# A change to a kernel

A Trainium2 kernel in raw Bass. Each change is traced through the code before it is run; then its result is given, and at the end why.

## The inputs

From the reference program:

~~~python
kernel_name = 'mk_prb_d1_jaxref_r8_9037d1'
_drawn_inputs = setup_inputs
def setup_inputs(seed: int=0):
    np.random.seed(seed)
    _w = jnp.asarray
    def _L0_attn_setup():
        import jax, jax.numpy as jnp
        import numpy as np
        EMBED_DIM = 128
        NUM_HEADS = 16
        HEAD_DIM = EMBED_DIM // NUM_HEADS
        BATCH = 2
        SEQ = 256
        NEG_INF = float('-inf')
        key = jax.random.key(seed)
        k1, k2, k3, k4, k5 = jax.random.split(key, 5)
        return {'query': jax.random.normal(k1, (BATCH, SEQ, EMBED_DIM), dtype=jnp.float32), 'key': jax.random.normal(k2, (BATCH, SEQ, EMBED_DIM), dtype=jnp.float32), 'value': jax.random.normal(k3, (BATCH, SEQ, EMBED_DIM), dtype=jnp.float32), 'in_proj_weight': jax.random.normal(k4, (3 * EMBED_DIM, EMBED_DIM), dtype=jnp.float32) * (1.0 / np.sqrt(EMBED_DIM)), 'out_proj_weight': jax.random.normal(k5, (EMBED_DIM, EMBED_DIM), dtype=jnp.float32) * (1.0 / np.sqrt(EMBED_DIM))}
    _L0_attn_in = _L0_attn_setup()
    def _L0_ffn_setup():
        import jax, jax.numpy as jnp
        import numpy as np
        H, I, E_ROUTED, TOP_K = (128, 352, 7, 2)
        B, S = (4, 256)
        def _expert(h, g, u, d):
            return jnp.einsum('...i,hi->...h', jax.nn.silu(h @ g.T) * (h @ u.T), d)
        key = jax.random.key(seed)
        ks = jax.random.split(key, 10)
        sc = 0.02
        return {'x': jax.random.normal(ks[0], (B, S, H), dtype=jnp.float32), 'sg': jax.random.normal(ks[1], (I, H), dtype=jnp.float32) * sc, 'su': jax.random.normal(ks[2], (I, H), dtype=jnp.float32) * sc, 'sd': jax.random.normal(ks[3], (H, I), dtype=jnp.float32) * sc, 'rg': jax.random.normal(ks[4], (E_ROUTED, I, H), dtype=jnp.float32) * sc, 'ru': jax.random.normal(ks[5], (E_ROUTED, I, H), dtype=jnp.float32) * sc, 'rd': jax.random.normal(ks[6], (E_ROUTED, H, I), dtype=jnp.float32) * sc, 'wr': jax.random.normal(ks[7], (E_ROUTED, H), dtype=jnp.float32) * sc, 'rb': jnp.zeros((E_ROUTED,), dtype=jnp.float32)}
    _L0_ffn_in = _L0_ffn_setup()
    _d = {'L0_attn_query': _L0_attn_in['query'], 'L0_attn_key': _L0_attn_in['key'], 'L0_attn_value': _L0_attn_in['value'], 'L0_attn_in_proj_weight': _L0_attn_in['in_proj_weight'], 'L0_attn_out_proj_weight': _L0_attn_in['out_proj_weight'], 'L0_ffn_sg': _L0_ffn_in['sg'], 'L0_ffn_su': _L0_ffn_in['su'], 'L0_ffn_sd': _L0_ffn_in['sd'], 'L0_ffn_rg': _L0_ffn_in['rg'], 'L0_ffn_ru': _L0_ffn_in['ru'], 'L0_ffn_rd': _L0_ffn_in['rd'], 'L0_ffn_wr': _L0_ffn_in['wr'], 'L0_ffn_rb': _L0_ffn_in['rb']}
    _x0 = _d['L0_attn_query']
    _d['L0_attn_query'] = jax.random.normal(jax.random.fold_in(jax.random.key(seed), 1), (16, 256, 128), dtype=_x0.dtype)
    del _x0
    return _d
def setup_inputs(seed=0):
    import zlib
    import numpy as np
    out = dict(_drawn_inputs(seed))
    spreads = {'L0_ffn_rb': (0.0, 0.8)}
    factors = {'L0_ffn_sg': 5.812,
     'L0_ffn_su': 5.644,
     'L0_ffn_sd': 5.678,
     'L0_ffn_rg': 8.0,
     'L0_ffn_ru': 8.0,
     'L0_ffn_rd': 8.0,
     'L0_ffn_wr': 8.0}
    for name, (base, spread) in spreads.items():
        noise = np.random.default_rng([zlib.crc32(name.encode()), seed]).standard_normal(out[name].shape)
        drawn = base * np.exp(spread * noise) if base else spread * noise
        out[name] = jnp.asarray(drawn.astype(out[name].dtype))
    for name, factor in factors.items():
        out[name] = (out[name] * factor).astype(out[name].dtype)
    return out
~~~

## The kernel

This version passes the check below. Parts that the changes do not touch are left out, as marked.

~~~python
from contextlib import ExitStack
import numpy as np
import concourse.bass as bass
from concourse import mybir
F32 = mybir.dt.float32
F32R = mybir.dt.float32r
BF16 = mybir.dt.bfloat16
I32 = mybir.dt.int32
U32 = mybir.dt.uint32
ALU = mybir.AluOpType
ACT = mybir.ActivationFunctionType
AX = mybir.AxisListType
NB, SEQ, EMB = 16, 256, 128
HEADS, HD = 16, 8
QUADS = 4
NQ = NB * QUADS
TILES = NB * SEQ // 128
EXPERTS, INNER = 8, 352
ROUTED, TOPK = EXPERTS - 1, 2
TS = 512
NR = (TOPK * NB * SEQ + ROUTED * (TS - 1)) // TS
NSH = NB * SEQ // TS
NT = NR + NSH
SUB = TS // 128
MT = 3
# ... lines 26 to 32 left out
WB = 3 * 128
# ... lines 34 to 37 left out
GROUP = 4
NG = TILES // GROUP
NK = 6
ROW = EMB + 2
NXG, NYS = 7, 4
R_MAX = 24
NEG = -1e30
SCALE = float(HD) ** -0.5
EPS = 1e-5
C_ID, C_MASK, C_LT, C_ONE, C_THR, C_IDX, C_TRI = 0, 128, 256, 384, 388, 396, 396 + NR
# ... lines 48 to 55 stand in the diff
    c[:, C_ID:C_ID + 128] = np.eye(128)
    c[:, C_MASK:C_MASK + 128] = np.where(p[:, None] >= p[None, :], 0.0, NEG)
    c[:, C_LT:C_LT + 128] = p[:, None] < p[None, :]
    c[:, C_ONE] = p % HD < 2
    c[:, C_THR:C_THR + 8] = TS * np.arange(8)
    c[:, C_IDX:C_IDX + NR] = np.arange(NR)
    c[:, C_TRI:C_TRI + ROUTED * ROUTED] = np.tril(np.ones((ROUTED, ROUTED))).reshape(-1)
    t = np.arange(TILES)
    c[:, C_ROW:C_ROW + TILES] = t // SUB * TS + SUB * p[:, None] + t % SUB
    return c
def expert_loads(e):
# ... lines 67 to 69 left out
    parts = [(t, c, 128)]
# ... lines 71 to 74 left out
def build(nc, x_d, small_d, rb_d, w_d, const_d, out_d):
    with ExitStack() as ctx:
        def sb(name, shape, dt=F32):
            return ctx.enter_context(nc.sbuf_tensor("sb_" + name, shape, dt))
# ... lines 79 to 87 left out
        ident_r = sb("ident_r", [128, 128], F32R)
# ... lines 89 to 93 left out
        ident = const[:, C_ID:C_ID + 128]
        wd = nc.dram_tensor("wd", (EXPERTS * 128, 2 * WC), F32).ap()
        xs_d = nc.dram_tensor("xs", (NR * TS, ROW), F32).ap()
        ys_d = nc.dram_tensor("ys", (TOPK * NB * SEQ, EMB), F32).ap()
        qk_d = nc.dram_tensor("qk", (4 * HEADS * 32, 512), F32).ap()
        work = sb("work", [128, 5120])
        ring = sb("ring", [128, 5120], F32R)
        P = [work[:, 1536 * k:1536 * k + 1536] for k in range(2)]
        v_sb = [work[:, 3072 + 1024 * k:4096 + 1024 * k].rearrange("p (s h c) -> p s h c", s=2, h=HEADS)
                for k in range(2)]
        qk4 = [ring[:, 512 * k:512 * k + 512] for k in range(NK)]
# ... lines 105 to 117 stand in the diff
        lt_b = sb("lt_b", [128, 128], BF16)
        ones_b = sb("ones_b", [128, 128], BF16)
        stats = sb("stats", [128, TILES, 6])
        mv = sb("mv", [128, TILES, 2])
# ... lines 122 to 127 stand in the diff
        blocks = [buf.rearrange("p (t m c) -> p t m c", t=MT, m=3) for buf in stage]
        rt_buf = sb("rt_buf", [128, 7, 8 * TILES])
# ... lines 130 to 138 left out
        xg = [xn_flat[:, SUB * ROW * k:SUB * ROW * (k + 1)].rearrange("p (j e) -> p j e", j=SUB) for k in range(NXG)]
# ... lines 140 to 145 left out
        hh, hl, oh, xth, xtl, ol = [fr[2 * k:2 * k + 2] for k in range(6)]
        yg = [[v_all[:, 16 + 8 * a + SUB * k:16 + 8 * a + SUB * k + SUB, :] for k in range(TOPK)] for a in range(2)]
# ... lines 148 to 162 stand in the diff
        s_sml = sem("s_sml")
        s_cst = sem("s_cst")
        s_rb = sem("s_rb")
# ... lines 166 to 172 stand in the diff
        s = {n: sem("s_" + n) for n in names.split()}
        s_qk = [sem(f"s_qk{k}") for k in range(NK)]
# ... lines 175 to 188 left out
        STEPS = range(-12, NQ + 3)
        FRONT = {0: range(-12, -8), 2: range(-8, -4), 5: [-4], 7: [-3], 9: [-2], 11: [-1]}
        REST = range(0, NQ + 3)
# ... lines 192 to 198 stand in the diff
        def isq(n):
            return 0 <= n < NQ
# ... lines 201 to 207 stand in the diff
            for k in range(NG):
                part = slice(GROUP * k, GROUP * k + GROUP)
                sp.dma_start(x_sb[:, part, :], x_v[:, part, :]).then_inc(s_in[k], 16)
                if k == 0:
                    sp.dma_start(const[:, :], const_d).then_inc(s_cst, 16)
                    sp.dma_start(small[:, :], small_d).then_inc(s_sml, 16)
            sp.dma_start(rb[:, :], rb_d.partition_broadcast(128)).then_inc(s_rb, 16)
            def load_expert(e):
                if e >= 2:
                    sp.wait_ge(s["wsp"], e - 1)
                else:
                    sp.wait_ge(s["stz"], e + 1)
                whole, parts, _ = expert_loads(e)
                sp.dma_start(blocks[e % 2][:, 0:2, :, :], w_v[:, whole:whole + 2, :, :]).then_inc(s_wld[e % 2], 16)
                for t, a, z in parts:
                    sp.dma_start(blocks[e % 2][:, 2, 0:2, a:z], w_v[:, t, 0:2, a:z]).then_inc(s_wld[e % 2], 16)
                    sp.dma_start(blocks[e % 2][a:z, 2, 2, :], w_v[a:z, t, 2, :]).then_inc(s_wld[e % 2], 16)
            def store_expert(e):
                sp.wait_ge(s["wsp"], e + 1)
                sp.dma_start(wd[128 * e:128 * e + 128, :], wb[e % 3][:, :].bitcast(F32)).then_inc(s_wd[e % 3], 16)
            def heads_rows(b, r, a, z):
                rows = qk_d[b % 4 * 512:b % 4 * 512 + 512, a:z]
                return rows.rearrange("(g x) c -> g x c", x=32)[:, HD * r:HD * r + HD, :]
            sp.wait_ge(s["kzero"], 1)
            sp.wait_ge(s["kone"], 1)
            for b in range(4):
                sp.dma_start(heads_rows(b, 3, 0, 512), qk_f[:, :]).then_inc(s_one, 16)
            for n in STEPS:
                b, j = quad(n)
                if j == 2 and isb(b + 3):
# ... lines 238 to 244 stand in the diff
                                         src[:, a:z].bitcast(F32)).then_inc(s_qd, 16)
                if isq(n + NK):
# ... lines 247 to 253 stand in the diff
                    sp.dma_start(qk4[m % NK].bitcast(F32), qk_d[row:row + 128, :]).then_inc(s_qk[m % NK], 16)
                if (n + 4) % 3 == 0 and 0 <= (n + 4) // 3 < EXPERTS:
# ... lines 256 to 267 stand in the diff
                if i >= 3:
                    sp.wait_ge(s["dn"], MT * (i - 2))
                if i < NR:
                    e = sp.value_load(etab[0:1, i:i + 1], min_val=0, max_val=ROUTED - 1)
                    rows = wd[bass.ds(e * 128, 128), :]
                else:
                    rows = wd[ROUTED * 128:EXPERTS * 128, :]
                sp.dma_start(wb[i % 3][:, :].bitcast(F32), rows).then_inc(s_wb[i % 3], 16)
            def load_tokens(i):
                if i >= NR:
                    return
                if i >= NXG:
                    k = i - NXG
                    sp.wait_ge(s_ys[k % NYS], SUB * 16 * (k // NYS + 1))
                sp.dma_start(xg[i % NXG], xs_d[TS * i:TS * i + TS, :].rearrange("(p j) e -> p j e", j=SUB))\
                    .then_inc(s_xg[i % NXG], 16)
            def load_results(c):
                if c >= NSH:
                    return
                if c >= 2:
                    sp.wait_ge(s["ob"], UPDATED[NSH + c - 2])
# ... lines 289 to 292 left out
            sp.wait_ge(s["tabs"], 1)
            for k in range(3):
                sp.wait_ge(s_wd[k], 16 * len(range(k, EXPERTS, 3)))
            load_weights(0)
            sp.wait_ge(s_disp, TOPK * TILES * 16)
            sp.wait_ge(s["lg"], NB)
# ... lines 299 to 305 left out
            for k in range(NYS):
                sp.wait_ge(s_ys[k], SUB * 16 * len(range(k, NR, NYS)))
            for c in range(2):
                load_results(c)
            for c in range(NSH):
                load_results(c + 2)
                sp.wait_ge(s["ob"], max(UPDATED[c], UPDATED[NSH + c]))
                sp.dma_start(out_v[:, SUB * c:SUB * c + SUB, :], x_sb[:, SUB * c:SUB * c + SUB, :]).then_inc(s["out"], 16)
            sp.wait_ge(s["out"], NSH * 16)
        @block.gpsimd
        def _(pool):
            pool.memset(qk_f[:, 0:256], 0.0).then_inc(s["kzero"], 1)
            pool.wait_ge(s_cst, 16)
# ... lines 319 to 324 stand in the diff
                    last = pool.tensor_scalar(xn_all[:, t, 0:EMB], x_sb[:, t, :], mv[:, t, 0:1], rstd[:, t:t + 1],
                                              ALU.subtract, ALU.mult)
                last.then_inc(s["xp"], 1)
            for k, buf in enumerate(v_sb):
# ... lines 329 to 335 stand in the diff
                if k == 0:
                    pool.wait_ge(s_wld[e % 2], LOADED[e])
                    if e >= 3:
                        pool.wait_ge(s_wd[e % 3], 16 * (e // 3))
                pool.tensor_copy(wb[e % 3][:, part], stage[e % 2][:, part]).then_inc(s["wcp"], 1)
                pool.wait_ge(s["wcp"], MT * e + k + 1)
                pool.tensor_tensor(wb[e % 3][:, low], stage[e % 2][:, part], wb[e % 3][:, part].bitcast(F32),
                                   ALU.subtract).then_inc(s["wlo"], 1)
# ... lines 344 to 346 left out
                _, _, (a, z) = expert_loads(min(e + 2, EXPERTS - 1))
# ... lines 348 to 351 left out
            def send(k, t):
                pool.indirect_dma_start(out=xs_d, out_offset=bass.IndirectOffsetOnAxis(ap=posu[:, k, t:t + 1], axis=0),
                                        in_=xn_all[:, t, :], in_offset=None).then_inc(s_disp, 16)
# ... lines 355 to 369 stand in the diff
                    pool.wait_ge(s["v1"], 2)
                    if b >= 2:
                        pool.wait_ge(s["PV"], 4 * (b - 1))
                    pool.tensor_copy(v_sb[b % 2][:, :, :, 0:HD],
                                     v_all[:, 2 * b:2 * b + 2, :].rearrange("p s (h d) -> p s h d", h=HEADS))\
                        .then_inc(s["va"], 1)
                if 0 <= n + 1 < MT * EXPERTS:
                    split_block((n + 1) // MT, (n + 1) % MT)
                for m in range(sent(n - 1), sent(n)):
# ... lines 379 to 385 stand in the diff
            def attention_low(c):
                pool.wait_ge(s["oh"], c + 1)
                if c >= 2:
                    pool.wait_ge(s["dn"], MT * (NR + c - 2) + 1)
                pool.tensor_tensor(ol[c % 2], o_all[:, c * TS:(c + 1) * TS], oh[c % 2].bitcast(F32),
                                   ALU.subtract).then_inc(s["ol"], 1)
            for i in range(NR):
# ... lines 393 to 395 left out
                for j in range(SUB):
# ... lines 397 to 410 left out
        def _(act):
# ... lines 412 to 415 left out
            def deviations(k):
                act.wait_ge(s["var"], 2 * k + 2)
                part = slice(GROUP * k, GROUP * k + GROUP)
                act.activation(std[:, part], mv[:, part, 1], ACT.Sqrt, bias=eps[:, 0:1]).then_inc(s_std, 1)
            def values(f):
                act.wait_ge(s["V"], f + 1)
                both = VB[f % 3].rearrange("p (t c) -> p t c", t=2)
# ... lines 423 to 449 stand in the diff
                if isq(n - 1):
                    act.wait_ge(s["PV"], n)
                    if isq(n + 2):
                        act.wait_ge(s["Mt"], n + 3)
# ... lines 454 to 464 stand in the diff
                if n == NQ - 1:
# ... lines 466 to 468 left out
            def high_tokens(f):
                act.wait_ge(s["xT"], f + 1)
                act.activation(xh_all[:, f * SEQ:(f + 1) * SEQ], TX[f % 3], ACT.Copy).then_inc(s["xh"], 1)
            high_tokens(0)
            for f in range(NB):
# ... lines 474 to 478 left out
                if f == 2 * NG - 4:
# ... lines 480 to 485 stand in the diff
                act.wait_ge(s["G"], u + 1)
# ... lines 487 to 489 left out
            def high(u):
# ... lines 491 to 493 left out
                act.activation(hh[u % 2], hf[u % 2], ACT.Copy).then_inc(s["hh"], 1)
            def tokens_high(i):
# ... lines 496 to 500 left out
                act.activation(xth[i % 2], XT, ACT.Copy).then_inc(s["xth"], 1)
            def result(i):
# ... lines 503 to 505 left out
                act.activation(ysb[i % 2], Y[i % 2], ACT.Copy).then_inc(s["Yc"], 1)
            act.wait_ge(s["PV"], NQ)
            tokens_high(0)
            for u in range(NT * MT + 3):
# ... lines 510 to 514 left out
                if m == 0 and NR <= i < NT:
# ... lines 516 to 518 left out
                    act.activation(oh[c % 2], o_all[:, c * TS:(c + 1) * TS], ACT.Copy).then_inc(s["oh"], 1)
# ... lines 520 to 524 left out
        def _(pe):
            def mm3(out, wh, wl, xh_, xl_, start, stop):
                pe.matmul(out, wh, xh_, start=start, stop=False, skip_group_check=True)
                pe.matmul(out, wh, xl_, start=False, stop=False, skip_group_check=True)
                return pe.matmul(out, wl, xh_, start=False, stop=stop, skip_group_check=True)
            def values(f):
# ... lines 531 to 533 left out
                for t in range(2):
                    cols = slice(f * SEQ + 128 * t, f * SEQ + 128 * t + 128)
                    for k, (lh, w) in enumerate(((xh_all, small_h), (xl_all, small_h), (xh_all, small_l))):
                        last = pe.matmul(VB[f % 3][:, 136 * t:136 * t + 136], lh[:, cols], w[:, S_V:S_R + 8],
                                         start=(t == 0 and k == 0), stop=(k == 2), skip_group_check=True)
# ... lines 539 to 546 stand in the diff
                    pe.wait_ge(s["lk"], b + 4)
                if j == 2 and isb(b - 1):
                    pe.wait_ge(s["oT"], b)
                if n in N_COUNT:
                    pe.wait_ge(s["cnt"], N_COUNT.index(n) + 1)
            def side(n):
# ... lines 553 to 559 stand in the diff
                    mm3(out, small_h[:, o:o + 128], small_l[:, o:o + 128], xh_all[:, cols], xl_all[:, cols],
                        True, True).then_inc(s["pk" if j else "pq"], 1)
# ... lines 562 to 568 stand in the diff
                    pe.wait_ge(s["onesb"], 1)
# ... lines 570 to 659 stand in the diff
                elif f % 2:
# ... lines 661 to 664 left out
                    pe.wait_ge(s["lg"], f - 2)
# ... lines 666 to 671 stand in the diff
            for f in range(NB):
                values(f)
                if f + 2 < NB:
                    tokens_across(f + 2)
# ... lines 676 to 689 stand in the diff
                k = min(i, NR) % 3
                return wb[k][:, 0:WC], wb[k][:, WC:2 * WC]
            def tokens(i):
# ... lines 693 to 695 left out
                return xh_all[:, c * TS:(c + 1) * TS], xl_all[:, c * TS:(c + 1) * TS]
            def gate_up(u):
# ... lines 698 to 706 left out
                for o, k, ev in ((U, 1, "U"), (G, 0, "G")):
                    cols = slice(WB * m + 128 * k, WB * m + 128 * k + 128)
                    mm3(o[u % 2], wh[:, cols], wl[:, cols], *tokens(i), True, True).then_inc(s[ev], 1)
            def down(u):
# ... lines 711 to 722 left out
                cols = slice(WB * m + 256, WB * m + 384)
                last = mm3(y, wh[:, cols], wl[:, cols], hh[u % 2], hl[u % 2], m == 0 and i < NR, m == MT - 1)
                last.then_inc(s["dn"], 1)
            def tokens_in(i):
# ... lines 727 to 731 left out
                for k in range(SUB):
                    last = pe.transpose(XT[:, 128 * k:128 * k + 128], xg[i % NXG][:, k, 0:EMB], ident)
                last.then_inc(s["xgT"], 1)
            def result_out(i):
# ... lines 736 to 741 left out
                for k in range(SUB):
                    last = pe.transpose(YT[:, 128 * k:128 * k + 128], ysb[i % 2][:, 128 * k:128 * k + 128], ident)
                last.then_inc(s["YT"], 1)
# ... lines 745 to 756 left out
        def _(dve):
            def statistics(k):
                part = range(GROUP * k, GROUP * k + GROUP)
                dve.wait_ge(s_in[k], 16)
                for t in part:
                    last = dve.bn_stats(stats[:, t, :], x_sb[:, t, :])
                last.then_inc(s["var"], 1)
                dve.wait_ge(s["var"], 2 * k + 1)
                for t in part:
                    last = dve.bn_aggr(mv[:, t, :], stats[:, t, :])
                last.then_inc(s["var"], 1)
            def normal(k):
                part = slice(GROUP * k, GROUP * k + GROUP)
# ... lines 770 to 773 left out
                for f in (2 * k, 2 * k + 1):
                    if f >= 4 and f % 2 == 0:
                        continue
                    for t in (2 * f, 2 * f + 1):
                        last = dve.tensor_scalar(xn_all[:, t, 0:EMB], x_sb[:, t, :], mv[:, t, 0:1], rstd[:, t:t + 1],
                                                 ALU.subtract, ALU.mult)
                    last.then_inc(s["xn"], 1)
            def routing():
                n = ROUTED
                cnt = 0
                def rt(ins):
# ... lines 785 to 802 left out
                for e in range(n):
                    ins = dve.memset(r_b[:, e, :], float(n - 1 - e))
# ... lines 805 to 840 left out
                total, tiles, ends, begins = [r_e[:, k, 0:n] for k in range(4)]
# ... lines 842 to 858 left out
                rt(dve.tensor_tensor(a, a, begins.unsqueeze(2).to_broadcast([128, n, TILES]), ALU.add))
                yield
                for k, m in enumerate((m_0, m_1)):
                    rt(dve.tensor_tensor(c, a, m[:, 0:n, :], ALU.mult))
# ... lines 863 to 868 left out
                rt(dve.tensor_tensor(past, const[:, C_IDX:C_IDX + NR].unsqueeze(2).to_broadcast([128, NR, n]),
                                     ends.unsqueeze(1).to_broadcast([128, NR, n]), ALU.is_ge))
                rt(dve.tensor_reduce(rt_buf[:, 4, 0:NR], past, AX.X, ALU.add))
# ... lines 872 to 908 stand in the diff
                    dve.wait_ge(s["T"], n - 1)
                    if isq(n - 3):
# ... lines 911 to 922 stand in the diff
                    dve.tensor_tensor(qk_l[:, part], side_out(n), qk_h[:, part].bitcast(F32),
                                      ALU.subtract).then_inc(s["lk" if j else "lq"], 1)
                if n in N_COUNT:
                    k = N_COUNT.index(n)
# ... lines 927 to 936 stand in the diff
                dve.memset(blocks[e][:, 2, 0:2, a:z], 0.0)
                dve.memset(blocks[e][a:z, 2, 2, :], 0.0).then_inc(s["stz"], 1)
            def low_tokens(f):
                cols = slice(f * SEQ, (f + 1) * SEQ)
                dve.wait_ge(s["xh"], f + 1)
                dve.tensor_tensor(xl_all[:, cols], TX[f % 3], xh_all[:, cols].bitcast(F32), ALU.subtract)\
# ... lines 943 to 948 left out
            dve.tensor_tensor(small_l[:, :], small[:, :], small_h[:, :].bitcast(F32), ALU.subtract)\
# ... lines 950 to 967 left out
            def tokens_low(i):
# ... lines 969 to 971 left out
                dve.tensor_tensor(xtl[i % 2], XT, xth[i % 2].bitcast(F32), ALU.subtract).then_inc(s["xtl"], 1)
# ... lines 973 to 979 left out
            def low(u):
# ... lines 981 to 983 left out
                dve.tensor_tensor(hl[u % 2], hf[u % 2], hh[u % 2].bitcast(F32),
                                  ALU.subtract).then_inc(s["hl"], 1)
            updates = 0
            def result(i):
                nonlocal updates
                dve.wait_ge(s["YT"], i + 1)
                if i < NR:
                    if i >= NYS:
                        dve.wait_ge(s_ys[i % NYS], SUB * 16 * (i // NYS))
# ... lines 993 to 996 left out
                else:
                    c = i - NR
                    rows = x_sb[:, SUB * c:SUB * c + SUB, :]
# ... lines 1000 to 1005 left out
            def mixed(c):
                nonlocal updates
                rows = x_sb[:, SUB * c:SUB * c + SUB, :]
# ... lines 1009 to 1049 left out
~~~

## The check

Each version is built for the chip and then run in the instruction-level simulator with its race detector on. The run must end, and the outputs must be finite and agree with the reference within bounds. A version can fail by a data race, a semaphore race, a deadlock, NaN or inf, wrong values, a read of memory that it has not written, or a refusal by the build. The simulator fills memory that was never written with NaN and refuses most reads of bytes that still belong to an earlier tile.

## Change 1, to the kernel above

~~~diff
--- before.py
+++ after.py
@@ -48,8 +48,8 @@
 C_ROW = C_TRI + ROUTED * ROUTED + 1
 C_ALL = C_ROW + TILES
 S_IN, S_V, S_R, S_OUT, S_ALL = 0, 256, 384, 392, 520
-S0_AT, S1_AT = (0, 128, 1280, 1408), (256, 512, 768, 1024)
-T0_AT, T1_AT = (0, 512, 768, 1024), (256, 384, 1408, 1280)
+HEAD = 384
+PAIRS = ((0, 1), (2, 3))
 def constants():
     c = np.zeros((128, C_ALL), np.float32)
     p = np.arange(128)
@@ -105,13 +105,13 @@
         q4 = [qk4[k][:, 0:256] for k in range(NK)]
         k4 = [qk4[k][:, 256:512] for k in range(NK)]
         q4b = [ring[:, 512 * NK + 256 * k:512 * NK + 256 * k + 256] for k in range(2)]
-        mexp = [sb(f"mexp{k}", [128, 2, 128], F32R) for k in range(2)]
+        mexp = [sb(f"mexp{k}", [128, 2, 128], F32R) for k in range(3)]
         negm = sb("negm", [128, 2, 4])
         qk_h = sb("qk_h", [128, 512], F32R)
         qk_l = sb("qk_l", [128, 512], F32R)
         qk_f = sb("qk_f", [128, 512])
         ot = sb("ot", [128, 256])
-        on = sb("on", [128, 2, 128])
+        on = [sb(f"on{k}", [128, 2, 128]) for k in range(2)]
         rden = sb("rden", [128, 2, 4])
         mask_b = sb("mask_b", [128, 128], BF16)
         ident_b = sb("ident_b", [128, 128], BF16)
@@ -122,6 +122,7 @@
         rstd = sb("rstd", [128, TILES])
         std = sb("std", [128, TILES])
         eps = sb("eps", [128, 1])
+        busy = sb("busy", [128, 512], BF16)
         warm = sb("warm", [128, 3])
         ones = o_all[:, 1024:1024 + SUB * ROW]
         stage = [o_all[:, 1552 + WC * k:1552 + WC * (k + 1)] for k in range(2)]
@@ -148,15 +149,11 @@
         ids = xn_all[:, :, EMB].bitcast(U32)
         gains = xn_all[:, :, EMB + 1]
         ps = ctx.enter_context(nc.psum_tensor("ps", [128, 8, 512], F32))
-        SR = ps[:, 0:3, :].rearrange("p b k -> p (b k)")
-        TR = ps[:, 3:6, :].rearrange("p b k -> p (b k)")
-        S0 = [SR[:, c:c + 128] for c in S0_AT]
-        S1 = [SR[:, c:c + 256] for c in S1_AT]
-        T0 = [TR[:, c:c + 256] for c in T0_AT]
-        T1 = [TR[:, c:c + 128] for c in T1_AT]
+        S = [ps[:, h, 0:HEAD] for h in range(4)]
+        T = [ps[:, 4 + h % 2, 0:HEAD] for h in range(4)]
         J, X = ps[:, 6, :], ps[:, 7, :]
-        TX = [ps[:, 3 + k, 0:256] for k in range(3)]
-        VB = [ps[:, 3 + k, 0:272] for k in range(3)]
+        TX = [ps[:, 4 + k, 0:256] for k in range(3)]
+        VB = [ps[:, 4 + k, 0:272] for k in range(3)]
         G, U, Y = [ps[:, k, :] for k in (0, 1)], [ps[:, k, :] for k in (2, 3)], [ps[:, k, :] for k in (4, 5)]
         XT, YT = ps[:, 6, :], ps[:, 7, :]
         s_in = [sem(f"s_in{k}") for k in range(NG)]
@@ -166,7 +163,7 @@
         s_zero = sem("s_zero")
         s_prep = sem("s_prep")
         s_std = sem("s_std")
-        names = ("R1 pq pk hq hk lq lk S maxa maxb mhi mx Mt q4b ST ex sel PV OT T rc nm "
+        names = ("pq pk hq hk lq lk S max mhi mx Mt q4b ST ex sel PV OT T rc nm busy "
                  "xn xp xT xh xl V va lg tT oT wcp wlo wzg wsp rs var0 var rt rx selb id0 id1 cnts cnt pos tabs "
                  "split stz kzero kone mexp0 ones1 onesb vz v1 "
                  "G U s mul hh hl dn Yc YT yo xgT xth xtl oh ol ysum ob out")
@@ -192,7 +189,6 @@
         SENDS = TOPK * TILES
         def sent(n):
             return min(SENDS, max(0, (n - N_SEND + 1) * SENDS // (NQ - 2 - N_SEND)))
-        ROUTING = (2, 1, 1, 3, 3, 3, 3, 3, 3, 3, 2, 3, 3, 2, 2, 2, 2, 2, 2, 2, 3, 2, 3, 2, 2, 2, 0, 2)
         N_TURN = next(n for n in STEPS if sent(n) >= TILES) + 1
         def quad(n):
             return n // 4, n % 4
@@ -201,7 +197,7 @@
         def isb(b):
             return 0 <= b < NB
         def side_out(n):
-            return J[:, 256:512] if n < -4 and n % 4 == 1 else X[:, 256:512]
+            return ps[:, n % 4, 256:512] if n < -4 else X[:, 256:512]
         block = ctx.enter_context(nc.Block())
         @block.sync
         def _(sp):
@@ -238,7 +234,7 @@
                     sp.wait_ge(s["lq"], b + 4)
                     sp.wait_ge(s["lk"], b + 4)
                     if isb(b - 1):
-                        sp.wait_ge(s["ST"], 4 * b)
+                        sp.wait_ge(s["ST"], 8 * b)
                     for r, q, k in ((0, qk_h, qk_h), (1, qk_l, qk_h), (2, qk_h, qk_l)):
                         for a, z, src in ((0, 512, q),) if q is k else ((0, 256, q), (256, 512, k)):
                             sp.dma_start(heads_rows(b + 3, r, a, z),
@@ -247,7 +243,7 @@
                     m = n + NK
                     sp.wait_ge(s_qd, m // 4 * 80 + 80)
                     if isq(n):
-                        sp.wait_ge(s["ST"], n + 1)
+                        sp.wait_ge(s["ST"], 2 * n + 2)
                     else:
                         sp.wait_ge(s_one, 64)
                     row = m // 4 % 4 * 512 + m % 4 * 128
@@ -256,12 +252,11 @@
                     load_expert((n + 4) // 3)
                 if (n - 2) % 3 == 0 and 0 <= (n - 2) // 3 < EXPERTS:
                     store_expert((n - 2) // 3)
-                if n in (3, 5, 7, 9):
-                    if n == 3:
+                if 0 <= n + 1 < NR:
+                    if n == -1:
                         sp.wait_ge(s["ones1"], 1)
-                    a, z = [NR * k // 4 for k in ((n - 3) // 2, (n - 1) // 2)]
-                    sp.dma_start(xs_d.rearrange("(p a r) e -> p a (r e)", p=128, r=SUB)[:, a:z, :],
-                                 ones.unsqueeze(1).to_broadcast([128, z - a, SUB * ROW])).then_inc(s_zero, 16)
+                    rows = xs_d[TS * (n + 1):TS * (n + 2), :].rearrange("(p j) e -> p (j e)", j=SUB)
+                    sp.dma_start(rows, ones).then_inc(s_zero, 16)
             def load_weights(i):
                 if i > NR:
                     return
@@ -319,6 +314,7 @@
             pool.tensor_copy(qk_f[:, 256:512], const[:, C_ONE:C_ONE + 1].to_broadcast([128, 256])).then_inc(s["kone"], 1)
             for buf in mexp:
                 pool.memset(buf[:, :, :].bitcast(F32), 0.0).then_inc(s["mexp0"], 1)
+            pool.memset(ones, 1.0).then_inc(s["ones1"], 1)
             for f in range(4, NB, 2):
                 pool.wait_ge(s["rs"], f // 2 + 1)
                 for t in (2 * f, 2 * f + 1):
@@ -329,7 +325,6 @@
                 pool.memset(buf, 0.0).then_inc(s["vz"], 1)
                 pool.wait_ge(s["vz"], k + 1)
                 pool.memset(buf[:, :, :, HD:HD + 1], 1.0).then_inc(s["v1"], 1)
-            pool.memset(ones, 1.0).then_inc(s["ones1"], 1)
             pool.memset(ones_b[:, :], 1.0).then_inc(s["onesb"], 1)
             def split_block(e, k):
                 part, low = slice(WB * k, WB * k + WB), slice(WC + WB * k, WC + WB * k + WB)
@@ -355,15 +350,11 @@
             for n in STEPS:
                 b, j = quad(n)
                 if isq(n):
-                    parts = P[n % 2].rearrange("p (k q) -> p k q", q=128)
-                    if isq(n + 3):
-                        pool.wait_ge(s["mx"], n + 4)
-                    if n < len(ROUTING):
-                        pool.wait_ge(s["rt"], sum(ROUTING[:n + 1]))
-                    pool.wait_ge(s["ex"], n + 1)
-                    for o in (parts[:, 0:12:2, :], parts[:, 3:12:8, :]):
+                    for k, pair in enumerate(PAIRS[::-1]):
+                        pool.wait_ge(s["ex"], 2 * n + k + 1)
+                        o = P[n % 2][:, HEAD * pair[0]:HEAD * pair[0] + 512].rearrange("p (k q) -> p k q", q=128)
                         pool.affine_select(out=o, in_=o, compare_op=ALU.is_ge, fill=0.0, base=0,
-                                           pattern=[[0, o.shape[1]], [1, 128]], channel_multiplier=-1)\
+                                           pattern=[[0, 4], [1, 128]], channel_multiplier=-1)\
                             .then_inc(s["sel"], 1)
                 if j == 0 and isb(b):
                     pool.wait_ge(s["lg"], b + 1)
@@ -379,7 +370,7 @@
                     if m == 0:
                         pool.wait_ge(s["id0"], 1)
                         pool.wait_ge(s["pos"], 1)
-                        pool.wait_ge(s_zero, 64)
+                        pool.wait_ge(s_zero, NR * 16)
                     if m == TILES:
                         pool.wait_ge(s["id1"], 1)
                     send(m // TILES, m % TILES)
@@ -423,27 +414,33 @@
                 act.activation(v_all[:, 2 * f:2 * f + 2, :], both[:, :, 0:128], ACT.Copy)
                 act.activation(logit[:, :, 2 * f:2 * f + 2], both[:, :, 128:136].rearrange("p t e -> p e t"),
                                ACT.Copy).then_inc(s["lg"], 1)
+            def queries(m):
+                if isq(m):
+                    act.wait_ge(s["Mt"], m + 1)
+                    if isq(m - 2):
+                        act.wait_ge(s["ST"], 2 * m - 2)
+                    act.activation(q4b[m % 2], J[:, 0:256], ACT.Copy).then_inc(s["q4b"], 1)
             def step(n):
                 b, j = quad(n)
                 if isq(n):
-                    act.wait_ge(s["ST"], n + 1)
-                    if isq(n - 2):
-                        act.wait_ge(s["PV"], n - 1)
-                    act.activation(P[n % 2], TR, ACT.Exp, scale=SCALE).then_inc(s["ex"], 1)
+                    for k, pair in enumerate(PAIRS[::-1]):
+                        act.wait_ge(s["ST"], 2 * n + k + 1)
+                        if isq(n - 2):
+                            act.wait_ge(s["PV"], n - 1)
+                        part = P[n % 2][:, HEAD * pair[0]:HEAD * pair[0] + 2 * HEAD]
+                        act.activation(part.rearrange("p (k h q) -> p h k q", h=2, q=128),
+                                       ps[:, 4:6, 0:HEAD].rearrange("p h (k q) -> p h k q", q=128), ACT.Exp,
+                                       scale=SCALE).then_inc(s["ex"], 1)
                 if j in (0, 1) and isb(b + 3):
                     act.wait_ge(s["pk" if j else "pq"], b + 4)
-                    if isq(n - 2):
-                        act.wait_ge(s["T"], n - 1)
                     if isb(b + 2):
                         act.wait_ge(s_qd, b * 80 + 240)
                     act.activation(qk_h[:, 256 * j:256 * j + 256], side_out(n), ACT.Copy)\
                         .then_inc(s["hk" if j else "hq"], 1)
                 if j == 2 and isb(b - 1):
                     act.wait_ge(s["tT"], b)
-                    if isq(n - 2):
-                        act.wait_ge(s["T"], n - 1)
                     if b == 5:
-                        act.wait_ge(s_zero, 64)
+                        act.wait_ge(s_zero, NR * 16)
                     if b == 7:
                         act.wait_ge(s["wsp"], EXPERTS)
                     act.activation(o_all[:, (b - 1) * SEQ:b * SEQ], side_out(n), ACT.Copy).then_inc(s["oT"], 1)
@@ -454,11 +451,8 @@
                     if isq(n - 2):
                         act.wait_ge(s["T"], n - 1)
                     act.activation(ot[:, :], J[:, 256:512], ACT.Copy).then_inc(s["OT"], 1)
-                if isq(n + 2):
-                    act.wait_ge(s["Mt"], n + 3)
-                    if isq(n):
-                        act.wait_ge(s["ST"], n + 1)
-                    act.activation(q4b[n % 2], J[:, 0:256], ACT.Copy).then_inc(s["q4b"], 1)
+                if n >= 0:
+                    queries(n + 2)
                 if n == 2:
                     act.wait_ge(s["rt"], 3)
                     act.activation(r_a[:, 0:ROUTED, :], r_b[:, 0:ROUTED, :], ACT.Exp).then_inc(s["rx"], 1)
@@ -480,6 +474,8 @@
                     load_table(1, ACT.Exp)
                 for n in FRONT.get(f, ()):
                     step(n)
+            for m in range(2):
+                queries(m)
             for n in REST:
                 step(n)
             def gate(u):
@@ -539,8 +535,6 @@
                 last.then_inc(s["V"], 1)
             def bank_read(n):
                 b, j = quad(n)
-                if isq(n - 2):
-                    pe.wait_ge(s["nm"], n - 1)
                 if j == 0 and isb(b + 3):
                     pe.wait_ge(s["lq"], b + 4)
                 if j == 1 and isb(b + 3):
@@ -553,7 +547,7 @@
                 b, j = quad(n)
                 out = side_out(n)
                 if j in (0, 1) and isb(b + 3):
-                    if n <= -4 and isb(b + 2):
+                    if n < -4 and isb(b + 2):
                         pe.wait_ge(s["lk" if j else "lq"], b + 3)
                     pe.wait_ge(s["xl"], b + 4)
                     cols, o = slice((b + 3) * SEQ, (b + 4) * SEQ), S_IN + 128 * j
@@ -562,7 +556,7 @@
                 if j == 2 and isb(b - 1):
                     pe.wait_ge(s["nm"], 4 * b)
                     for t in range(2):
-                        last = pe.transpose(out[:, 128 * t:128 * t + 128], on[:, t, :], ident)
+                        last = pe.transpose(out[:, 128 * t:128 * t + 128], on[(b - 1) % 2][:, t, :], ident)
                     last.then_inc(s["tT"], 1)
                 if n in N_COUNT:
                     pe.wait_ge(s["selb"], 1)
@@ -570,90 +564,95 @@
                     counted = (ones_b, lt_b)[N_COUNT.index(n)]
                     pe.matmul(out[:, 0:ROUTED * TILES], counted[:, :], selb[:, :], start=True, stop=True,
                               skip_group_check=True).then_inc(s["cnts"], 1)
+            def rows_of(h):
+                return slice(32 * h, 32 * h + 32)
             def t0(n, h):
-                if isq(n):
-                    g = slice(32 * h, 32 * h + 32)
-                    return pe.matmul(T0[h], k4[n % NK][g, 0:128], q4b[n % 2][g, :], start=True, stop=True,
-                                     skip_group_check=True)
+                k, q = k4[n % NK][rows_of(h), 0:128], q4b[n % 2][rows_of(h), :]
+                return pe.matmul(T[h][:, 128:HEAD], k, q, start=True, stop=True, skip_group_check=True)
             def t1(n, h):
-                if isq(n):
-                    g = slice(32 * h, 32 * h + 32)
-                    return pe.matmul(T1[h], k4[n % NK][g, 128:256], q4b[n % 2][g, 128:256], start=True, stop=True,
-                                     skip_group_check=True)
-            def s1(m, h, start=False):
-                if isq(m):
-                    g = slice(32 * h, 32 * h + 32)
-                    return pe.matmul(S1[h], q4[m % NK][g, 128:256], k4[m % NK][g, :], start=start, stop=False,
-                                     skip_group_check=True)
-            def s0(m, h, start=False):
-                if isq(m):
-                    g = slice(32 * h, 32 * h + 32)
-                    return pe.matmul(S0[h], q4[m % NK][g, 0:128], k4[m % NK][g, 0:128], start=start, stop=False,
-                                     skip_group_check=True)
-            def masked(out):
-                return pe.matmul(out, ident_b[:, :], mask_b[:, :].unsqueeze(1).to_broadcast([128, out.shape[1], 128]),
-                                 start=False, stop=False, skip_group_check=True)
-            def scores(n):
+                k, q = k4[n % NK][rows_of(h), 128:256], q4b[n % 2][rows_of(h), 128:256]
+                return pe.matmul(T[h][:, 0:128], k, q, start=True, stop=True, skip_group_check=True)
+            def s1(m, h):
+                q, k = q4[m % NK][rows_of(h), 128:256], k4[m % NK][rows_of(h), :]
+                return pe.matmul(S[h][:, 0:256], q, k, start=True, stop=False, skip_group_check=True)
+            def s0(m, h):
+                q, k = q4[m % NK][rows_of(h), 0:128], k4[m % NK][rows_of(h), 0:128]
+                return pe.matmul(S[h][:, 256:HEAD], q, k, start=False, stop=False, skip_group_check=True)
+            def masked(h):
+                out = S[h][:, 128:HEAD].rearrange("p (k c) -> p k c", k=2)
+                return pe.matmul(out, ident_b[:, :], mask_b[:, :].unsqueeze(1).to_broadcast([128, 2, 128]),
+                                 start=False, stop=True, skip_group_check=True)
+            def scores(n, half):
                 m = n + 3
+                (a, b), (c, d) = PAIRS[half], PAIRS[1 - half]
                 if isq(m):
                     pe.wait_ge(s_qk[m % NK], m // NK * 16 + 16)
                     if m:
-                        pe.wait_ge(s["maxa"], m)
-                        pe.wait_ge(s["maxb"], m)
+                        pe.wait_ge(s["max"], 2 * m - 1 + half)
                 if isq(n):
                     pe.wait_ge(s["q4b"], n + 1)
-                    if n:
-                        pe.wait_ge(s["ex"], n)
-                first = [t0(n, 0), t0(n, 1), s1(m, 2, True), t0(n, 3),
-                         t1(n, 0), s0(m, 1, True), s0(m, 2, True), t1(n, 3)]
-                [ins for ins in first if ins][-1].then_inc(s["R1"], 1)
+                    if n or half:
+                        pe.wait_ge(s["ex"], 2 * n + half)
                 if isq(m):
-                    blocks_of = SR.rearrange("p (k c) -> p k c", c=128)
-                    masked(blocks_of[:, 0:2, :])
-                    masked(blocks_of[:, 3:4, :])
-                    masked(blocks_of[:, 5:8:2, :])
-                    masked(blocks_of[:, 9:12, :])
-                pe.wait_ge(s["R1"], n + 4)
-                s1(m, 0), s1(m, 1), t0(n, 2), s1(m, 3)
-                s0(m, 0), t1(n, 1)
+                    s1(m, a)
+                    s1(m, b)
                 if isq(n):
-                    t1(n, 2).then_inc(s["ST"], 1)
+                    t0(n, c)
+                    t0(n, d)
                 if isq(m):
-                    s0(m, 3).then_inc(s["S"], 1)
+                    s0(m, a)
+                    s0(m, b)
+                if isq(n):
+                    t1(n, c)
+                    t1(n, d).then_inc(s["ST"], 1)
+                if isq(m):
+                    masked(a)
+                    masked(b).then_inc(s["S"], 1)
+            def maxima(m):
+                pe.wait_ge(s["mx"], m + 1)
+                if m:
+                    pe.wait_ge(s["q4b"], m)
+                for t in range(2):
+                    pe.matmul(J[:, 128 * t:128 * t + 128], mexp[m % 3][:, t, :], ident_r[:, :],
+                              start=(t == 0), stop=False, skip_group_check=True)
+                pe.matmul(J[:, 0:256], ident_r[:, :], q4[m % NK], start=False, stop=True,
+                          skip_group_check=True).then_inc(s["Mt"], 1)
+            def sums(n):
+                b, j = quad(n)
+                if isq(n + 2):
+                    pe.wait_ge(s["q4b"], n + 3)
+                pe.wait_ge(s["sel"], 2 * n + 2)
+                pe.wait_ge(s["va"], b + 1)
+                p = P[n % 2].rearrange("p (a k h q) -> p a h k q", a=2, h=2, q=128)
+                for h in range(4):
+                    pe.matmul(J[32 * h:32 * h + 32, 256:512], v_sb[b % 2][:, 0, 4 * j + h, :],
+                              p[:, h // 2, h % 2, 1:3, :], start=True, stop=False, skip_group_check=True)
+                for h in range(4):
+                    last = pe.matmul(J[32 * h:32 * h + 32, 384:512], v_sb[b % 2][:, 1, 4 * j + h, :],
+                                     p[:, h // 2, h % 2, 0, :], start=False, stop=True,
+                                     skip_group_check=True)
+                last.then_inc(s["PV"], 1)
             def step(n):
                 b, j = quad(n)
                 if isq(n) or isq(n + 3):
-                    scores(n)
-                if n > -4:
+                    scores(n, 0)
+                if isq(n - 2):
                     bank_read(n - 1)
-                side(n)
-                if isq(n - 2):
                     pe.wait_ge(s["OT"], n - 1)
                     for t in range(2):
                         last = pe.transpose(X[:, 128 * t:128 * t + 128], ot[:, 128 * t:128 * t + 128], ident)
                     last.then_inc(s["T"], 1)
-                if isq(n + 1):
-                    pe.wait_ge(s["q4b"], n + 2)
                 if isq(n - 1):
-                    bb, jj = quad(n - 1)
-                    pe.wait_ge(s["sel"], 2 * n)
-                    pe.wait_ge(s["va"], bb + 1)
-                    p = P[(n - 1) % 2]
-                    for h in range(4):
-                        pe.matmul(J[32 * h:32 * h + 32, 256:512], v_sb[bb % 2][:, 0, 4 * jj + h, :],
-                                  p[:, T0_AT[h]:T0_AT[h] + 256], start=True, stop=False, skip_group_check=True)
-                    for h in range(4):
-                        last = pe.matmul(J[32 * h:32 * h + 32, 384:512], v_sb[bb % 2][:, 1, 4 * jj + h, :],
-                                         p[:, T1_AT[h]:T1_AT[h] + 128], start=False, stop=True,
-                                         skip_group_check=True)
-                    last.then_inc(s["PV"], 1)
-                if isq(n + 2):
-                    pe.wait_ge(s["mx"], n + 3)
-                    for t in range(2):
-                        pe.matmul(J[:, 128 * t:128 * t + 128], mexp[n % 2][:, t, :], ident_r[:, :],
-                                  start=(t == 0), stop=False, skip_group_check=True)
-                    pe.matmul(J[:, 0:256], ident_r[:, :], q4[(n + 2) % NK], start=False, stop=True,
-                              skip_group_check=True).then_inc(s["Mt"], 1)
+                    sums(n - 1)
+                if isq(n) or isq(n + 3):
+                    scores(n, 1)
+                if n > -4:
+                    bank_read(n - 1)
+                if isq(n - 2):
+                    pe.wait_ge(s["nm"], n - 1)
+                side(n)
+                if n >= 0 and isq(n + 2):
+                    maxima(n + 2)
             def tokens_across(f):
                 if f < 4:
                     pe.wait_ge(s["xn"], f + 1)
@@ -666,6 +665,11 @@
                 for t in range(2):
                     last = pe.transpose(TX[f % 3][:, 128 * t:128 * t + 128], xn_all[:, 2 * f + t, 0:EMB], ident)
                 last.then_inc(s["xT"], 1)
+            def idle(count):
+                for _ in range(count):
+                    pe.matmul(X[:, :], busy[:, 0:128], busy[:, :], start=True, stop=True, skip_group_check=True)
+            pe.wait_ge(s["busy"], 1)
+            idle(14)
             pe.wait_ge(s_cst, 16)
             for f in range(2):
                 tokens_across(f)
@@ -676,14 +680,16 @@
                 for n in FRONT.get(f, ()):
                     if n == -3:
                         pe.wait_ge(s_prep, N_PREP)
-                    if n == -2:
+                        pe.wait_ge(s["lq"], 2)
                         pe.wait_ge(s["lk"], 2)
                     step(n)
             pe.wait_ge(s["lg"], NB)
+            for m in range(2):
+                maxima(m)
             for n in REST:
                 step(n)
             pe.wait_ge(s["q4b"], NQ)
-            pe.wait_ge(s["ex"], NQ)
+            pe.wait_ge(s["ex"], 2 * NQ)
             pe.wait_ge(s["nm"], NQ)
             pe.wait_ge(s["oT"], NB)
             def weights(i):
@@ -872,37 +878,20 @@
                 dve.tensor_scalar(etab[:, :], rt_buf[:, 4, 0:NR], float(n - 1), None, ALU.min).then_inc(s["tabs"], 1)
                 yield
             route = routing()
-            assert len(ROUTING) == 28
             def step(n):
                 b, j = quad(n)
                 m = n + 3
+                slots = mexp[m % 3][:, :, :].rearrange("p t (h c) -> p t h c", c=32)
+                def maximum(half):
+                    a, b = PAIRS[half]
+                    dve.wait_ge(s["S"], 2 * m + half + 1)
+                    if half == 0 and m:
+                        dve.wait_ge(s["mx"], m)
+                    dve.tensor_reduce(negm[:, 1, a:b + 1], ps[:, a:b + 1, 0:256], AX.X, ALU.max, negate=True)
+                    dve.tensor_reduce(negm[:, 0, a:b + 1], ps[:, a:b + 1, 256:HEAD], AX.X, ALU.max, negate=True)\
+                        .then_inc(s["max"], 1)
                 if isq(m):
-                    dve.wait_ge(s["S"], m + 1)
-                    if m:
-                        dve.wait_ge(s["mx"], m)
-                    dve.tensor_reduce(negm[:, 1, :], SR[:, 256:1280].rearrange("p (h k) -> p h k", h=4), AX.X,
-                                      ALU.max, negate=True).then_inc(s["maxa"], 1)
-                    ends = SR.rearrange("p (a k) -> p a k", k=128)
-                    for half, cols in enumerate((ends[:, 0:2, :], ends[:, 10:12, :])):
-                        last = dve.tensor_reduce(negm[:, 0, 2 * half:2 * half + 2], cols, AX.X, ALU.max, negate=True)
-                    last.then_inc(s["maxb"], 1)
-                    slots = mexp[m % 2][:, :, :].rearrange("p t (h c) -> p t h c", c=32)
-                    dve.wait_ge(s["maxa"], m + 1)
-                    dve.wait_ge(s["maxb"], m + 1)
-                    if m < 2:
-                        dve.wait_ge(s["mexp0"], m + 1)
-                    else:
-                        dve.wait_ge(s["Mt"], m - 1)
-                    dve.tensor_copy(slots[:, :, :, R_MAX], negm[:, :, :]).then_inc(s["mhi"], 1)
-                    dve.wait_ge(s["mhi"], m + 1)
-                    dve.tensor_tensor(slots[:, :, :, R_MAX + 1], negm[:, :, :], slots[:, :, :, R_MAX].bitcast(F32),
-                                      ALU.subtract).then_inc(s["mx"], 1)
-                if 0 <= n < len(ROUTING):
-                    next(route)
-                if j in (0, 1) and isb(b + 3):
-                    dve.wait_ge(s["hk" if j else "hq"], b + 4)
-                if j == 2 and isb(b - 1):
-                    dve.wait_ge(s["oT"], b)
+                    maximum(0)
                 if isq(n - 2):
                     j9 = (n - 2) % 4
                     view = X[:, 0:256].rearrange("p (t h c) -> p t h c", t=2, c=32)
@@ -911,12 +900,15 @@
                         dve.wait_ge(s["nm"], n - 2)
                     dve.reciprocal(rden[:, :, :], view[:, :, :, HD]).then_inc(s["rc"], 1)
                     dve.wait_ge(s["rc"], n - 1)
-                    if j9 == 0 and n - 2 >= 4:
-                        dve.wait_ge(s["tT"], (n - 2) // 4)
-                    dve.tensor_tensor(on[:, :, 32 * j9:32 * j9 + 32].rearrange("p t (h d) -> p t h d", h=4),
+                    if j9 == 0 and n - 2 >= 8:
+                        dve.wait_ge(s["tT"], (n - 2) // 4 - 1)
+                    dve.tensor_tensor(on[(n - 2) // 4 % 2][:, :, 32 * j9:32 * j9 + 32].rearrange("p t (h d) -> p t h d", h=4),
                                       view[:, :, :, 0:HD], rden[:, :, :].unsqueeze(3).to_broadcast([128, 2, 4, HD]),
                                       ALU.mult).then_inc(s["nm"], 1)
+                if isq(m):
+                    maximum(1)
                 if j in (0, 1) and isb(b + 3):
+                    dve.wait_ge(s["hk" if j else "hq"], b + 4)
                     if isb(b + 2):
                         dve.wait_ge(s_qd, b * 80 + 240)
                     part = slice(256 * j, 256 * j + 256)
@@ -927,10 +919,23 @@
                     dve.wait_ge(s["cnts"], k + 1)
                     dve.tensor_copy(rt_buf[:, 1 - k, 0:ROUTED * TILES], side_out(n)[:, 0:ROUTED * TILES])\
                         .then_inc(s["cnt"], 1)
+                if isq(m):
+                    dve.wait_ge(s["max"], 2 * m + 2)
+                    if m < 3:
+                        dve.wait_ge(s["mexp0"], m + 1)
+                    else:
+                        dve.wait_ge(s["Mt"], m - 2)
+                    dve.tensor_copy(slots[:, :, :, R_MAX], negm[:, :, :]).then_inc(s["mhi"], 1)
+                    dve.wait_ge(s["mhi"], m + 1)
+                    dve.tensor_tensor(slots[:, :, :, R_MAX + 1], negm[:, :, :], slots[:, :, :, R_MAX].bitcast(F32),
+                                      ALU.subtract).then_inc(s["mx"], 1)
+                if 0 <= n < 28:
+                    next(route)
                 if n == N_TURN:
                     dve.wait_ge(s_disp, TILES * 16)
                     dve.tensor_scalar(ids, const[:, C_ROW:C_ROW + TILES], float(NB * SEQ), None, ALU.add)
                     dve.tensor_copy(gains, wt[:, :]).then_inc(s["id1"], 1)
+            dve.memset(busy[:, :], 1.0).then_inc(s["busy"], 1)
             dve.memset(eps[:, :], EPS).then_inc(s["var0"], 1)
             for e in range(2):
                 _, _, (a, z) = expert_loads(e)
~~~

### Trace

1. Hunks in order.
 - Constants: the `S0_AT`/`T0_AT` tables give way to `HEAD = 384` and `PAIRS`.
 - SBUF: third `mexp`, second `on`, new `busy` (1 KiB per partition each).
 - PSUM: `S[h]` in banks 0-3, `T[h]` in 4 and 5, `TX`/`VB` in 4-6. `J`, `X` stay in 6, 7.
 - Semaphores: `R1`, `maxa`, `maxb` leave; `max`, `busy` come. `ROUTING` leaves. `side_out` uses banks 0-3 for n < -4.
 - SP: `ST` thresholds double; NR DMAs that fill `xs_d` from `ones`, one per step.
 - Pool: `ones` set earlier, two selects by pair, waits on `mx` and `rt` dropped.
 - ACT: `queries`, two Exps per quad, `T` waits dropped before side copies.
 - PE: scores in halves, `sums`, `maxima`, `idle`; new order.
 - DVE: `maximum(half)`, `on` by parity, `mx` and `next(route)` moved later.

2. Score layout. `s1` starts bank h and writes 0:256; `s0` with `start=False` writes 256:384, where the bits are clear, so it overwrites (the Trainium skill's PSUM page). `masked` adds on 128:384: keys 128-255 of query block 1, and block 0's diagonal. Both are diagonals. No second start falls inside the group.

3. Do row tiles meet in one bank, now that `R1` is gone? The tensor engine page forbids no overlap of row tiles in different banks; the PSUM page forbids it in one. Of the score matmuls, bank h of `S` gets only row group h plus the full-height `masked`, which shares row group h. In `T`, half 0 writes heads 2 and 3 (banks 4, 5), and half 1 writes 0 and 1 in the same banks after `pe.wait_ge(s["ex"], 2 * n + half)`. At n=0, half 1 waits for ex 1; at n=63, half 0 for 126. Closed.

4. Reuse of `S`. The wait is `max >= 2*m - 1 + half`. For m=1: half 0 waits for 1 (pair 0 of m=0), half 1 for 2. For m=63: 125 and 126. DVE may read banks 2, 3 while PE writes 0, 1: different banks. `negm` is guarded by `mx >= m` before half 0 and read after `max >= 2*m + 2`.

5. Probabilities. `T` has [t1 | t0], so k=0 is keys 128-255 with queries 128-255, k=1 the diagonal of block 0, k=2 the unmasked part. ACT stores (k h q) at 0 or 768, each 768 wide, ending at 1536. The select covers 512 columns, exactly k=0 and 1 of both heads. `sums` reads k 1:3 with value block 0 and k 0 with block 1. The counts `sel >= 2n+2` and `ex >= 2n+k+1` agree. The moving operand [128,2,128] meets a 256-column output; counts match, though whether the builder wants equal ranks is not shown.

6. Bank J, shared by `maxima`, `sums` and two ACT reads. Middle trip n=10: PE waits q4b 12, runs `sums(9)`, later `maxima(12)`. ACT waits PV 10 and Mt 13 before copying `ot`, then copies queries 12. At n=11 PE waits OT 10 and q4b 13 before `sums(10)`. So PE does not write J during a read. At n=63, `sums(62)` has no q4b wait, but OT 62 follows q4b 64 on ACT, which is FIFO. First trips: `maxima(0)` follows `lg >= NB`, so `VB` in bank 6 has been read; `maxima(1)` waits q4b 1. Each start clears only bits of a finished group.

7. Bank X. The dropped ACT waits on `T` need replacements: PE issues T transposes before `side(n)`, matmuls complete in order, and side also follows `nm >= n-1`. So pq, pk or tT implies both that PE's transposes ended and that DVE left the bank. The next transposes follow `bank_read(n-1)`, waiting lq, lk, oT or cnt. DVE reads the side half after hq or hk. Closed.

8. Front steps. Side outputs for -12, -11, -8, -7 use banks 0, 1; the second round waits lq/lk 1. `scores(-3)` waits lq 2 and lk 2, which cover -8 and -7. Step -4 is the first whose side output uses X; step -3's `bank_read(-4)` waits lq 3. Step -3 on DVE takes both maxima before waiting hk 3; PE issues both halves, with no max wait at m=0, before that side. No circle.

9. Buffers. `mexp[m%3]`: m=3 waits Mt 1, m=63 waits Mt 61, the maxima of m-3. m=0..2 wait for mexp0 1..3, matching three memsets. `on`: quad 8 waits tT 1, the transposes of batch 0 at step 6. `q4b[m%2]` waits ST 2m-2, the second half of m-2. SP's slot reuse waits ST 2n+2, its row-ring reuse ST 8b; both are doubled counts.

10. Wait cycle per step n. PE scores need q4b n+1 (ACT step n-2) and max from DVE step n-1. `sums(n-1)` needs sel 2n (Pool step n-1). `maxima(n+2)` needs mx n+3 (DVE step n-1) and q4b n+2 (ACT step n-1). OT at ACT step n needs Mt n+3, issued in PE step n. Every dependence points back or to an earlier line.

11. Filling of `xs_d`. NR = 11769 // 512 = 22; DMAs go out at n = -1..20, total 352 = `NR * 16`. ACT needs it at b=5, step 22. SP step 20 needs ST 42 and wsp 7, the latter from Pool step 19. Pool waits before its first send, whose `N_SEND` is left out; it also waits `pos` there, which `routing` yields late, after the counts, so steps past 20 are expected. `ones` spans columns 1024:1544; the first attention write there is b=5, after the wait. Its source shape [128,520] equals the rows view.

12. `next(route)` now runs after the `cnts` wait. Does any count step need a `selb` yielded at that same step? `N_COUNT` and the `selb` line are left out, so this cannot be decided. Conversely, a route stage using `cnt` now comes later, which is safe. ACT's `rt >= 3` at step 2 is met by DVE step 1.

13. Dropped Pool waits: the selects touch only `P`, ordered by `ex`; sends retain `pos`, `id0`, `s_zero`. `busy` is filled by DVE and awaited before `idle(14)`; bf16 operands and a 512-column fp32 output fit one bank. Growth is 3 KiB.

14. Weighing: no printed line shows a race, lost wait or wrong index. The riskiest access is bank J shared by `maxima`, `sums` and ACT, closed by `act.wait_ge(s["Mt"], n + 3)` with PE's waits on OT and q4b. The residue is the hidden position of `selb` against `N_COUNT` (a hang if it coincides) and the rank of the `sums` operand. The forecast is a pass.

Verdict before the run: it passes the check (chance of passing: 77 in 100).

### Result

The version passed the check.

## Why change 1 passed

A near version deadlocked:

~~~text
DeadlockException: Deadlock detected!
simulate(): machine quiescent with 10 timeline(s) still parked — deadlock:
  Core 0: PE waits for ACT, ACT waits for SP, SP waits for PE.
  Core 0: PE is stuck at I-5159 (EventSemaphore, just before kernel.py:643): s_oT (Sem144) is 4 and must be >= 5. ACT I-2372 (Activation, kernel.py:446) would add 1, but ACT is stuck at it; 11 more instructions would add to it.
  Core 0: ACT is stuck at I-2372 (Activation, kernel.py:446): s_zero (Sem111) is 320 and must be >= 352. SP I-304 (DMACopy, kernel.py:259) would add 16, but comes 2 instructions after I-301, where SP is stuck; 1 more instruction would add to it.
[cut]
~~~

From that version to this one:

~~~diff
--- before.py
+++ after.py
@@ -253,8 +253,8 @@
                 if (n - 2) % 3 == 0 and 0 <= (n - 2) // 3 < EXPERTS:
                     store_expert((n - 2) // 3)
-                if 3 <= n < 3 + NR:
-                    if n == 3:
+                if 0 <= n + 1 < NR:
+                    if n == -1:
                         sp.wait_ge(s["ones1"], 1)
-                    rows = xs_d[TS * (n - 3):TS * (n - 2), :].rearrange("(p j) e -> p (j e)", j=SUB)
+                    rows = xs_d[TS * (n + 1):TS * (n + 2), :].rearrange("(p j) e -> p (j e)", j=SUB)
                     sp.dma_start(rows, ones).then_inc(s_zero, 16)
             def load_weights(i):
@@ -315,4 +315,5 @@
             for buf in mexp:
                 pool.memset(buf[:, :, :].bitcast(F32), 0.0).then_inc(s["mexp0"], 1)
+            pool.memset(ones, 1.0).then_inc(s["ones1"], 1)
             for f in range(4, NB, 2):
                 pool.wait_ge(s["rs"], f // 2 + 1)
@@ -325,5 +326,4 @@
                 pool.wait_ge(s["vz"], k + 1)
                 pool.memset(buf[:, :, :, HD:HD + 1], 1.0).then_inc(s["v1"], 1)
-            pool.memset(ones, 1.0).then_inc(s["ones1"], 1)
             pool.memset(ones_b[:, :], 1.0).then_inc(s["onesb"], 1)
             def split_block(e, k):
~~~

The easiest place to break was the filling of `xs_d` from `ones`. At b=5, j=2 (step 22) ACT needs `act.wait_ge(s_zero, NR * 16)`, 22 × 16 = 352, before it overwrites columns that begin with `ones`.

The near version sent one DMA in each SP step 3 to 24. Through step 22 that is 20 DMAs, or 320, the value in the message. At step 23 SP first meets `sp.wait_ge(s["ST"], 2 * n + 2)`, 48, likely the wait at I-301. PE's `scores(23, 0)` brings ST only to 47; then `bank_read(22)` waits for oT 5. ACT would give that in step 22, but is held at `s_zero`. The cycle is PE to ACT to SP to PE.

The passing version uses `if 0 <= n + 1 < NR:`, so the 22 DMAs go out at steps -1 to 20. The last follows ST 42, which PE produces within step 20 without oT 5. ACT's wait at step 22 can then always be met. The rule, that a producer must not sit behind a wait that needs its own consumer, comes from the code and the message.

The trace in hindsight. Step 11 decided it: 22 DMAs at n = -1 to 20, ST 42 and wsp 7 before the last, and ACT's wait at step 22. Together with step 10's order of PE, ACT and DVE this closes the real risk, although step 14 names bank J as the riskiest access and step 11 does not follow the tie through `bank_read` and oT. 

Step 12 rested on left-out lines (`N_COUNT`, `selb`), and step 11's "steps past 20 are expected" was a guess about the first send. The pass settles that neither hangs in the simulator and that the build takes the operand of `sums` doubted in step 5. It settles nothing about a chip (not run).

To carry over. When DMAs are spread one per step over a queue that also waits on compute progress, count how many are issued before the step whose consumer needs the full total, and check that no wait ahead of the last one depends on that consumer.
